# A change to a kernel

A Trainium2 kernel in raw Bass. Each change is traced through the code before it is run; then its result is given, and at the end why.

## The inputs

From the reference program:

~~~python
kernel_name = 'mk_xattn_ffn_d2_seqx_r4_4a5bc8'
~~~

The reference program's inputs, by name, type and shape:

~~~text
x: float32 [4, 512, 256]
ctx_1024: float32 [4, 64, 256]
L0_xattn_tab_g: float32 [256]
L0_xattn_tab_b: float32 [256]
L0_xattn_vid_g: float32 [256]
L0_xattn_vid_b: float32 [256]
L0_xattn_Wq: float32 [256, 768]
L0_xattn_Wk: float32 [256, 768]
L0_xattn_Wv: float32 [256, 768]
L0_xattn_q_g: float32 [768]
L0_xattn_q_b: float32 [768]
L0_xattn_k_g: float32 [768]
L0_xattn_k_b: float32 [768]
L0_xattn_Wo: float32 [768, 256]
L0_xattn_bo: float32 [256]
L0_ffn_w_gate: float32 [1024, 256]
L0_ffn_w_up: float32 [1024, 256]
L0_ffn_w_down: float32 [256, 1024]
L1_xattn_W: float32 [256, 512]
L1_xattn_b: float32 [256]
L1_ffn_Wr: float32 [256, 8]
L1_ffn_Wg: float32 [8, 256, 512]
L1_ffn_Wu: float32 [8, 256, 512]
L1_ffn_Wd: float32 [8, 512, 256]
L1_ffn_Sg: float32 [256, 512]
L1_ffn_Su: float32 [256, 512]
L1_ffn_Sd: float32 [512, 256]
~~~

## The kernel

This version passes the check below. Parts that the changes do not touch are left out, as marked.

~~~python
import concourse.bass as bass
from concourse import mybir
from contextlib import ExitStack
class Steps:
    def __init__(self, sem, per=1, earlier=0):
        self.sem = sem
        self.per = per
        self.earlier = earlier
# ... lines 9 to 15 stand in the diff
                if 0 <= j - lag < count:
                    stage(j - lag, (j - lag) // unroll, (j - lag) % unroll)
# ... lines 18 to 33 stand in the diff
    ALU = mybir.AluOpType
    ACT = mybir.ActivationFunctionType
    X = mybir.AxisListType.X
    P = 128
    B, F, D = x.shape
    LC = ctx_in.shape[1]
    NT = B * F // P
    TB = F // P
    KC = D // P
    INNER = Wq.shape[1]
    DH = 64
    H = INNER // DH
    QC = INNER // P
    CT = B * LC // P
# ... lines 48 to 53 left out
    HI, LO = 0, 1
    E, DE = Wr.shape[1], Sg.shape[1]
# ... lines 56 to 60 left out
    TOP = 2
    NS = (TOP * B * F) // P + E - 1
    YR = 8
    es = ExitStack()
    with es:
# ... lines 66 to 69 left out
        def steps(name, per=1):
            return Steps(sem(name), per)
        waits_passed = sem("waits_passed")
        def wait_apart(engine, sem, value):
            engine.wait_ge(sem, value)
            engine.sem_inc(waits_passed, 1)
# ... lines 76 to 90 left out
        wr = sb("wr", [P, 2, KC, E], f16)
# ... lines 92 to 144 left out
        wl_raw = sb("wl_raw", [P, 2 * D * KC + KC * E], fp32, con2)
# ... lines 146 to 155 left out
        wflat = sb("wflat", [P, (E + 1) * 2 * WIDE + NT * 2 * D - 2 * WIDE], f16)
        wpart = wflat[:, 0:(E + 1) * 2 * WIDE].rearrange("p (g s n) -> p g s n", s=2, n=PART)
        wexp = wflat[:, 0:(E + 1) * 2 * WIDE].rearrange("p (e k s n) -> p e k s n", k=3, s=2, n=PART)
        zrow = wflat[:, E * 2 * WIDE:E * 2 * WIDE + NT * 2 * D].rearrange("p (t n) -> p t n", t=NT)
# ... lines 160 to 165 left out
        logits = sb("logits", [P, NT, E])
        r3 = sb("r3", [P, 5, NT, E])
        r2 = sb("r2", [P, 12, NT])
        r1 = sb("r1", [P, 6, E])
        w8i = sb("w8i", [P, E], i32)
        w8 = sb("w8", [P, E])
        A16 = sb("A16", [P, NT, E], f16)
        idx = sb("idx", [P, 2, NT], i32)
        tile_no = sb("tile_no", [P, NS])
        tcmp = sb("tcmp", [P, NS, E - 1])
        tsum = sb("tsum", [P, NS])
        tile_e = sb("tile_e", [P, NS], i32)
# ... lines 178 to 188 left out
        q_sum, q_mean, q_scale = sem("q_sum"), sem("q_mean"), sem("q_scale")
        Q_y, Q_c, Q_r, Q_w, Q_t, Q_o = (steps(n) for n in ("Q_y", "Q_c", "Q_r", "Q_w", "Q_t", "Q_o"))
        s_part = [sem(f"s_part{i}") for i in range(4)]
        s_const, s_fill, s_fill2, s_late = sem("s_const"), sem("s_fill"), sem("s_fill2"), sem("s_late")
        split_hi, split_lo = steps("split_hi"), steps("split_lo")
# ... lines 194 to 199 left out
        lnb_dve, lnb_pool = steps("lnb_dve"), steps("lnb_pool")
        A_z, A_t, A_f, A_hi, A_lo = steps("A_z", 2), steps("A_t"), steps("A_f", 2), steps("A_hi"), steps("A_lo")
        B_q, B_s, B_r, B_n, B_t, B_hi, B_lo = (steps("B_q"), steps("B_s", 6), steps("B_r"), steps("B_n"),
                                               steps("B_t"), steps("B_hi"), steps("B_lo"))
        C_s, C_m, C_e, C_r, C_p, C_t = (steps("C_s"), steps("C_m", 2), steps("C_e"), steps("C_r", 2),
                                        steps("C_p"), steps("C_t"))
        C_phi, C_plo, C_w, C_x = steps("C_phi"), steps("C_plo"), steps("C_w"), steps("C_x")
        C_b = steps("C_b")
        D_s, D_r, D_z, D_t, D_c, D_g = (steps("D_s", 3), steps("D_r"), steps("D_z", 7), steps("D_t"),
                                        steps("D_c"), steps("D_g"))
        D_a, D_h, D_1, D_2, D_u, D_v, D_y, D_x = (steps("D_a"), steps("D_h", 5), steps("D_1"), steps("D_2"),
                                                  steps("D_u"), steps("D_v"), steps("D_y"), steps("D_x"))
        E_ = {k: steps(f"EF_{k}", per) for k, per in
              (("s", 3), ("r", 1), ("z", 1), ("t", 1), ("hi", 1), ("lo", 1), ("b", 1), ("m", 1), ("x", 1))}
        EF = [E_, {k: Steps(c.sem, c.per, NT) for k, c in E_.items()}]
        s_out = sem("s_out")
        f_row_hi, f_row, f_log = steps("f_row_hi"), steps("f_row"), steps("f_log")
        g_chain, g_pe, g_act = sem("g_chain"), sem("g_pe"), sem("g_act")
        routed = sem("routed")
        s_zero, s_scatter = sem("s_zero"), sem("s_scatter")
        X_m, X_hi, X_lo = steps("X_m"), steps("X_hi"), steps("X_lo")
        x_hi, x_lo = steps("x_hi"), steps("x_lo")
        RUNS = {}
        for n in ("sa", "ex"):
            RUNS[n] = {k: steps(f"{n}_{k}") for k in ("g", "a", "h", "t", "hi", "lo", "y", "o")}
        RUNS["sb"] = {k: Steps(c.sem, 1, NT // 2) for k, c in RUNS["sa"].items()}
        x_t, x_c = steps("x_t"), steps("x_c")
# ... lines 227 to 229 left out
        comb = steps("comb", 2)
        xrows = nc.dram_tensor("xrows", [NS * P, 2 * D], f16, kind="Internal").ap()
        yrows = nc.dram_tensor("yrows", [NS * P, D], fp32, kind="Internal").ap()
# ... lines 233 to 254 left out
        def _(sp):
# ... lines 256 to 261 left out
            for i, w in enumerate((Wk, Wv, Wq, Wo)):
                sp.dma_start(att_w(i).rearrange("p (k n) -> p k n", n=w.shape[1]), rows(w)).then_inc(s_w[i], 16)
            for i, w in enumerate((w_gate, w_up, w_down)):
# ... lines 265 to 267 left out
            parts = [Sg, Su, Sd] + [w[one(e)].rearrange("e h n -> (e h) n") for e in range(E) for w in (Wg, Wu, Wd)]
            for g, w in enumerate(parts):
# ... lines 270 to 274 left out
            def load_rows(t, b, m):
                if not isinstance(t, int) or t >= 4:
# ... lines 277 to 282 left out
            skewed(sp, [(0, load_rows), (6, store_rows)], NS, 4)
# ... lines 284 to 287 left out
            skewed(sp, [(0, store_out)], NT, 2)
            sp.wait_ge(s_out, 16 * NT)
        @block.gpsimd
        def _(pool):
# ... lines 292 to 298 left out
            nc.gpsimd.affine_select(out=ident[:], in_=ident[:], compare_op=ALU.not_equal, fill=1.0,
                                    base=0, pattern=[[-1, P]], channel_multiplier=1).then_inc(s_fill, 1)
# ... lines 301 to 305 left out
            nc.gpsimd.affine_select(out=before16[:], in_=before16[:], compare_op=ALU.is_ge, fill=0.0,
                                    base=-1, pattern=[[1, P]], channel_multiplier=-1).then_inc(s_fill2, 1)
# ... lines 308 to 322 left out
            pool.wait_ge(s_const, 8)
            for k in range(2):
                h = slice(k * DH, (k + 1) * DH)
                if k == 0:
                    pool.wait_ge(k_rstd, CT)
                else:
                    pool.wait_ge(qb_ready, 1)
                nc.gpsimd.tensor_copy(qbm[h, :, k, :],
                                      hvec[h, 1, :].unsqueeze(2).to_broadcast([DH, QC, P])).then_inc(qb_ready, 1)
            pool.wait_ge(qb_ready, 2)
# ... lines 333 to 339 stand in the diff
                nc.gpsimd.tensor_tensor(sm[:, k, :].rearrange("p (h j) -> p h j", j=DH),
                                        sm[:, k, :].rearrange("p (h j) -> p h j", j=DH),
                                        red[:, k, 1, :].unsqueeze(2).to_broadcast([P, H, DH]),
                                        ALU.mult).then_inc(C_p.sem, 1)
                nc.gpsimd.tensor_tensor(xs[:, one(t), :], xs[:, one(t), :], bo_b[:].unsqueeze(1),
# ... lines 345 to 358 stand in the diff
            def x_m(t, b, m):
                pool.wait_ge(s_part[m], 16 * (b + 1))
                nc.gpsimd.tensor_tensor(part_in[:, m, :], part_in[:, m, :], scale_w[:].to_broadcast([P, PART]),
                                        ALU.mult).then_inc(X_m.sem, 1)
            def x_s(t, b, m):
# ... lines 364 to 371 stand in the diff
                def e_b(t, b, m):
                    wait_apart(pool, S["z"].sem, S["z"].upto(t))
                    nc.gpsimd.tensor_tensor(xs[:, one(t), :], xs[:, one(t), :], bias_l1[:, one(b), :],
                                            ALU.add).then_inc(S["b"].sem, 1)
                def f_r(t, b, m):
                    k = m % 2
                    wait_apart(pool, f_row_hi.sem, f_row_hi.upto(t))
# ... lines 379 to 393 stand in the diff
            for t in range(NT):
                for k in range(TOP):
                    nc.gpsimd.indirect_dma_start(xrows, bass.IndirectOffsetOnAxis(idx[:, k, t:t + 1], 0),
                                                 zrow[:, t, :], None).then_inc(s_scatter, 16)
            for i in range(2):
                pool.wait_ge(s_ys[i], 16 * ((NS + 1 - i) // 2))
            pool.wait_ge(x_lo.sem, 3 * (E + 1) - GD)
            for t in range(NT):
                if t >= YR:
                    pool.wait_ge(comb.sem, comb.upto(t - YR))
# ... lines 404 to 407 left out
        def _(dve):
# ... lines 409 to 430 left out
            with dve.Fori(0, NT // 4) as i:
# ... lines 432 to 497 left out
            def a_z(t, b, m):
                if not isinstance(t, int) or t >= 2:
# ... lines 500 to 504 left out
            skewed(dve, [(4, a_lo), (0, a_z)], NT // 2, 2)
# ... lines 506 to 530 left out
            v.tensor_scalar(wsc[:, 4:7], banks(7)[:, 0:3], 1.0 / (FI * D), 1e-5, ALU.mult, ALU.max).then_inc(q_scale, 1)
            dve.wait_ge(q_scale, 1)
            v.reciprocal(wsc[:, 8:11], wsc[:, 4:7]).then_inc(q_scale, 1)
            def b_s(t, b, m):
# ... lines 535 to 539 left out
                v.bn_aggr(mv[:, m, :], st[:, m, :]).then_inc(B_s.sem, 1)
                dve.wait_ge(B_s.sem, B_s.upto(t, 3))
                v.tensor_scalar(small[:, m, 0:1], mv[:, m, 1:2], WS ** -2, EPS, ALU.mult, ALU.add).then_inc(B_s.sem, 1)
            def b_s2(t, b, m):
                dve.wait_ge(B_r.sem, B_r.upto(t))
                v.tensor_scalar(small[:, m, 2:3], small[:, m, 1:2], 1.0 / WS, None, ALU.mult).then_inc(B_s.sem, 1)
                dve.wait_ge(B_s.sem, B_s.upto(t, 5))
                v.scalar_tensor_tensor(small[:, m, 3:4], mv[:, m, 0:1], -1.0, small[:, m, 2:3],
                                       ALU.mult, ALU.mult).then_inc(B_s.sem, 1)
            def b_lo(t, b, m):
                dve.wait_ge(B_hi.sem, B_hi.upto(t))
# ... lines 551 to 557 stand in the diff
                v.tensor_reduce(red[:, k, 0, :], sm[:, k, :].rearrange("p (h j) -> p h j", j=DH), X,
                                ALU.add).then_inc(C_r.sem, 1)
                dve.wait_ge(C_r.sem, C_r.upto(t, 1))
                v.reciprocal(red[:, k, 1, :], red[:, k, 0, :]).then_inc(C_r.sem, 1)
            def c_x(t, b, m):
                dve.wait_ge(C_b.sem, C_b.upto(t))
                dve.wait_ge(C_w.sem, C_w.upto(t))
                v.scalar_tensor_tensor(xs[:, one(t), :], banks(4 + m % 2)[:, 0:D].unsqueeze(1), 1.0 / WS,
                                       xs[:, one(t), :], ALU.mult, ALU.add).then_inc(C_x.sem, 1)
            def c_plo(t, b, m):
                dve.wait_ge(C_phi.sem, C_phi.upto(t))
                v.tensor_tensor(pT[:, m % 2, LO, :], banks(2, 2)[:, 0:INNER], pT[:, m % 2, HI, :], ALU.subtract).then_inc(C_plo.sem, 1)
            def c_m(t, b, m):
                k = m % 2
                dve.wait_ge(C_s.sem, C_s.upto(t))
                S = banks(0, 2)[:, 0:INNER].rearrange("p (h j) -> p h j", j=DH)
                v.tensor_reduce(red[:, k, 0, :], S, X, ALU.max).then_inc(C_m.sem, 1)
                dve.wait_ge(C_m.sem, C_m.upto(t, 1))
# ... lines 576 to 582 stand in the diff
                                       ALU.mult, ALU.add).then_inc(D_x.sem, 1)
            def d_h1(t, b, m):
                dve.wait_ge(D_a.sem, D_a.upto(t))
                if not isinstance(t, int) or t >= 2:
                    dve.wait_ge(D_2.sem, D_2.upto(t - 2))
                v.scalar_tensor_tensor(hh[:, m % 2, :], banks(2, 2), sc0[:, m % 2, 4:5], hg[:], ALU.mult,
                                       ALU.mult).then_inc(D_h.sem, 1)
            def d_h2(t, b, m):
                dve.wait_ge(D_h.sem, D_h.upto(t, 1))
                v.tensor_reduce(sc1[:, m, 0:1], hh[:, m % 2, :], X, ALU.max, apply_absolute_value=True).then_inc(D_h.sem, 1)
            def d_h3(t, b, m):
                dve.wait_ge(D_h.sem, D_h.upto(t, 2))
                v.tensor_scalar(sc1[:, m, 1:2], sc1[:, m, 0:1], 1.0 / 127.0, 1e-5 / 127.0, ALU.mult,
                                ALU.max).then_inc(D_h.sem, 1)
            def d_h4(t, b, m):
                dve.wait_ge(D_h.sem, D_h.upto(t, 3))
                v.reciprocal(sc1[:, m, 2:3], sc1[:, m, 1:2]).then_inc(D_h.sem, 1)
                v.tensor_scalar(sc1[:, m, 3:4], sc1[:, m, 1:2], wsc[:, 6:7], None, ALU.mult).then_inc(D_h.sem, 1)
            def d_z1(t, b, m):
# ... lines 602 to 605 left out
            def d_z2(t, b, m):
                dve.wait_ge(D_z.sem, D_z.upto(t, 1))
                v.tensor_reduce(sc0[:, m % 2, 0:1], xc[:, m % 2, :], X, ALU.max, apply_absolute_value=True).then_inc(D_z.sem, 1)
            def d_z3(t, b, m):
# ... lines 610 to 612 left out
            def d_z4(t, b, m):
# ... lines 614 to 617 left out
            def d_z5(t, b, m):
# ... lines 619 to 621 left out
            def d_z6(t, b, m):
                k = m % 2
                dve.wait_ge(D_z.sem, D_z.upto(t, 6))
                if not isinstance(t, int) or t >= 2:
                    dve.wait_ge(D_t.sem, D_t.upto(t - 2))
                v.tensor_scalar(zq[:, k, :], xc[:, k, :], MAGIC + 127.0, MAGIC, ALU.min, ALU.subtract).then_inc(D_z.sem, 1)
            def layer_stats(S):
                def first(t, b, m):
                    v.bn_stats(st[:, m % 2, 0:6], xs[:, one(t), :]).then_inc(S.sem, 1)
                def second(t, b, m):
                    wait_apart(dve, S.sem, S.upto(t, 1))
                    v.bn_aggr(mv[:, m % 2, :], st[:, m % 2, 0:6]).then_inc(S.sem, 1)
                def third(t, b, m):
                    dve.wait_ge(S.sem, S.upto(t, 2))
                    v.tensor_scalar(small[:, m % 2, 0:1], mv[:, m % 2, 1:2], EPS, None, ALU.add).then_inc(S.sem, 1)
                return first, second, third
# ... lines 638 to 646 stand in the diff
                    v.scalar_tensor_tensor(xs[:, one(t), :], banks(2 + m % 2)[:, 0:D].unsqueeze(1), 1.0 / WS, xs[:, one(t), :],
                                           ALU.mult, ALU.add).then_inc(S["x"].sem, 1)
                def ef_lo(t, b, m):
                    dve.wait_ge(S["hi"].sem, S["hi"].upto(t))
                    v.tensor_tensor(zT[:, LO, :, tile_cols(t)], banks(m % 2)[:, 0:D].rearrange("p (k n) -> p k n", k=KC),
# ... lines 652 to 658 stand in the diff
                                    small[:, k, 1:2], ALU.subtract, ALU.mult).then_inc(S["z"].sem, 1)
                def f_l(t, b, m):
                    dve.wait_ge(S["m"].sem, S["m"].upto(t))
                    v.tensor_scalar(logits[:, one(t), :], banks(2 + m % 2)[:, 0:E].unsqueeze(1), 1.0 / WS, None,
# ... lines 663 to 679 stand in the diff
                ins.then_inc(g_chain, 1)
                dve.wait_ge(g_chain, gn[0])
            def over_e(a):
                return a.unsqueeze(2).to_broadcast([P, NT, E])
            def over_t(a):
                return a.unsqueeze(1).to_broadcast([P, NT, E])
            sh, eq, oh1, oh2, sl = (r3[:, k] for k in range(5))
            m1, b1, m2, b2, zs, e2, rz, p2, w1, w2, sl1, sl2 = (r2[:, k] for k in range(12))
            dve.wait_ge(f_log.sem, NT)
            dve.wait_ge(s_late, 4)
# ... lines 690 to 692 left out
            g(v.tensor_tensor(eq, eq, over_t(w8[:]), ALU.mult))
            g(v.tensor_reduce(b1, eq, X, ALU.max))
            g(v.tensor_tensor(oh1, over_t(w8[:]), over_e(b1), ALU.is_equal))
# ... lines 696 to 698 left out
            g(v.tensor_tensor(eq, eq, over_t(w8[:]), ALU.mult))
            g(v.tensor_reduce(b2, eq, X, ALU.max))
            g(v.tensor_tensor(oh2, over_t(w8[:]), over_e(b2), ALU.is_equal))
# ... lines 702 to 704 left out
            g(v.tensor_scalar(n8, banks(7)[:, NT * E:(NT + 1) * E], 1.0 / P, (P - 1.0) / P - 0.5 + 0.5 / P, ALU.mult, ALU.add))
            g(v.tensor_scalar(n8, n8, MAGIC, None, ALU.add))
            g(v.tensor_scalar(t8, n8, MAGIC, None, ALU.subtract))
            g(v.tensor_tensor_scan(i8, ones[:, 0:E], t8, 0.0, ALU.mult, ALU.add))
            g(v.tensor_tensor(s8, i8, t8, ALU.subtract))
            g(v.tensor_scalar(o8, s8, float(P), None, ALU.mult))
            g(v.tensor_tensor(sl, banks(7)[:, 0:NT * E].rearrange("p (t e) -> p t e", e=E), over_t(o8), ALU.add))
# ... lines 712 to 717 left out
            g(v.tensor_tensor(tcmp[:], tile_no[:].unsqueeze(2).to_broadcast([P, NS, E - 1]),
                              s8[:, 1:E].unsqueeze(1).to_broadcast([P, NS, E - 1]), ALU.is_ge))
            g(v.tensor_reduce(tsum[:], tcmp[:], X, ALU.add))
            v.tensor_copy(tile_e[:], tsum[:]).then_inc(routed, 1)
            def run(R, count, first_tile, experts, more=(), unroll=4):
                d = 1 if experts else 0
                def out_(t, b, m):
                    k = m % 2
                    dve.wait_ge(R["y"].sem, R["y"].upto(t))
                    if experts:
                        if not isinstance(t, int) or t >= 2:
                            dve.wait_ge(s_ys[k], 16 * ((t - k) // 2) if isinstance(t, int) else 16 * (2 * b + (m - k) // 2))
# ... lines 730 to 746 left out
                stages = [(2 + d, out_), (1 + d, lo), (d, h)]
                if experts:
                    stages.append((0, copy_x))
                skewed(dve, stages + list(more), count, unroll)
# ... lines 751 to 755 left out
            for t in range(GS, 3 * (E + 1) - GD):
                split_part(t, t // 4, t % 4)
            run(RUNS["ex"], NS, 0, True)
# ... lines 759 to 780 left out
            skewed(dve, [(0, later(comb_1)), (0, later(comb_2))], NT - YR, YR)
        @block.scalar
        def _(act):
            with nc.allow_non_contiguous_dma(reason="a few short vectors, features onto partitions; the router's rows"):
                for k, vec in enumerate((tab_g, tab_b, vid_g, vid_b)):
                    act.dma_start(vecs[:, k, :], vec.rearrange("(c p) -> p c", p=P)).then_inc(s_tab, 16)
                for k, vec in enumerate((q_g, q_b, k_g, k_b)):
# ... lines 788 to 802 left out
            for i, w in enumerate((wk, wv, wq, wo)):
# ... lines 804 to 813 left out
            act.dma_start(xrows.rearrange("(i p) d -> p i d", p=P),
                          zeros[:].unsqueeze(1).to_broadcast([P, NS, 2 * D])).then_inc(s_zero, 16)
            def a_f(t, b, m):
                act.wait_ge(A_t.sem, A_t.upto(t))
                if not isinstance(t, int) or t >= 2:
# ... lines 819 to 825 left out
            skewed(act, [(3, a_hi), (2, a_f)], NT // 2, 2)
# ... lines 827 to 847 left out
                act.wait_ge(VW_mm, r + 1)
                copy(VW_part(HI, r), banks(4 * (r % 2), 4), 1.0 / WS).then_inc(VS_hi, 1)
            q_bias_high(1)
            def b_n(t, b, m):
                if not isinstance(t, int) or t >= 2:
                    act.wait_ge(B_t.sem, B_t.upto(t - 2))
                act.wait_ge(B_s.sem, B_s.upto(t))
                nc.scalar.activation(nq[:, m, :], banks(2 * m, 2)[:, 0:INNER], ACT.Identity,
                                     bias=small[:, m, 3:4], scale=small[:, m, 2:3]).then_inc(B_n.sem, 1)
            def b_hi(t, b, m):
# ... lines 858 to 864 stand in the diff
                    act.wait_ge(C_w.sem, C_w.upto(t - 2))
                copy(pT[:, m % 2, HI, :], banks(2, 2)[:, 0:INNER]).then_inc(C_phi.sem, 1)
            def c_e(t, b, m):
                act.wait_ge(C_m.sem, C_m.upto(t))
                nc.scalar.activation(sm[:, m % 2, :], sm[:, m % 2, :], ACT.Exp, scale=DH ** -0.5).then_inc(C_e.sem, 1)
            def q_r(t, b, m):
                k = m % 2
                act.wait_ge(Q_c.sem, Q_c.upto(t))
                if not isinstance(t, int) or t >= 2:
                    act.wait_ge(Q_w.sem, Q_w.upto(t - 2))
                nc.scalar.activation(qr[:, k], qy[:, k], ACT.Copy, bias=MAGIC).then_inc(Q_r.sem, 1)
            def q_w(t, b, m):
                k = m % 2
                act.wait_ge(Q_r.sem, Q_r.upto(t))
                if not isinstance(t, int) or t >= 2:
                    act.wait_ge(Q_t.sem, Q_t.upto(t - 2))
                nc.scalar.activation(w16[:, k], qr[:, k], ACT.Copy, bias=-MAGIC).then_inc(Q_w.sem, 1)
            def q_o(t, b, m):
# ... lines 883 to 889 stand in the diff
            def d_a(t, b, m):
                act.wait_ge(D_g.sem, D_g.upto(t))
                nc.scalar.activation(hg[:], banks(0, 2), ACT.Silu, scale=sc0[:, m % 2, 3:4]).then_inc(D_a.sem, 1)
            def d_1(t, b, m):
                act.wait_ge(D_h.sem, D_h.upto(t))
                nc.scalar.activation(hh[:, m % 2, :], hh[:, m % 2, :], ACT.Copy, bias=MAGIC, scale=sc1[:, m, 2:3]).then_inc(D_1.sem, 1)
            def d_q(t, b, m):
                act.wait_ge(D_1.sem, D_1.upto(t))
                if not isinstance(t, int) or t >= 1:
                    act.wait_ge(D_u.sem, D_u.upto(t - 1))
                nc.scalar.activation(hq[:], hh[:, m % 2, :], ACT.Copy, bias=-MAGIC).then_inc(D_2.sem, 1)
            def d_c(t, b, m):
                act.wait_ge(D_t.sem, D_t.upto(t))
                copy(zqT[:, m % 2, :], banks(4 + m % 2).bitcast(f16)[:, 0:D]).then_inc(D_c.sem, 1)
            def x_h(t, b, m):
# ... lines 905 to 923 stand in the diff
            nc.scalar.activation(r3[:, 1], r3[:, 0], ACT.Exp).then_inc(g_act, 1)
            def run(R, count, first_tile, experts, more=()):
                d = 1 if experts else 0
                def hi(t, b, m):
                    k = m % 2
                    act.wait_ge(R["t"].sem, R["t"].upto(t))
                    if not isinstance(t, int) or t >= 2:
                        act.wait_ge(R["y"].sem, R["y"].upto(t - 2))
                    copy(ehT[:, k, HI, :], banks(4 + k)).then_inc(R["hi"].sem, 1)
                def silu(t, b, m):
# ... lines 934 to 936 left out
                skewed(act, [(1 + d, hi), (d, silu)] + list(more), count, 4)
# ... lines 938 to 942 left out
            for t in range(GS, 3 * (E + 1) - GD):
                split_part(t, t // 4, t % 4)
            run(RUNS["ex"], NS, 0, True)
            run(RUNS["sb"], NT // 2, NT // 2, False)
        @block.tensor
        def _(pe):
            def mm(dst, a, w, start=True, stop=True):
                return nc.tensor.matmul(dst, a, w, start=start, stop=stop)
            def product(dst, parts):
                for n, (ah, al, wh, wl) in enumerate(parts):
                    mm(dst, ah, wh, start=(n == 0), stop=False)
                    mm(dst, ah, wl, start=False, stop=False)
                    last = mm(dst, al, wh, start=False, stop=(n == len(parts) - 1))
                return last
            def transposes(dst, src, n, idn):
                for k in range(n):
                    last = nc.tensor.transpose(dst[:, k * P:(k + 1) * P], src[:, k * P:(k + 1) * P], idn[:])
                return last
            pe.wait_ge(s_const, 5)
            pe.wait_ge(ctx_z, CT)
            for c in range(CT):
                for k in range(KC):
                    at = k * CT * P + c * P
                    nc.tensor.transpose(banks(0)[:, at:at + P], z[:, c, k * P:(k + 1) * P], ident[:])
                    last = nc.tensor.transpose(banks(1)[:, at:at + P], cx[:, c, k * P:(k + 1) * P], ident[:])
            last.then_inc(ctx_t, 1)
            def wide(w, hl):
                return w[:, hl, :].rearrange("p (k n) -> p k n", k=KC)
            def project(dst, a_of, w):
                for lo, hi in ((0, BANK), (BANK, INNER)):
                    last = product(dst[:, lo:hi], [(a_of(HI, k), a_of(LO, k), wide(w, HI)[:, k, lo:hi],
                                                    wide(w, LO)[:, k, lo:hi]) for k in range(KC)])
                return last
# ... lines 976 to 981 left out
            for k in range(2 * KC):
                for e in range(KC):
                    last = nc.tensor.transpose(banks(4, 2)[:, k * D + e * P:k * D + (e + 1) * P],
                                               wl_raw[:, e * 2 * D + k * P:e * 2 * D + (k + 1) * P], ident[:])
            last.then_inc(l1_t, 1)
            pe.wait_ge(l1_ready, 4)
            for b in range(B):
                last = product(banks(6, 2)[:, b * D:(b + 1) * D],
                               [(crep[:, HI, k, b, :], crep[:, LO, k, b, :], wl1[:, HI, KC + k, :], wl1[:, LO, KC + k, :])
                                for k in range(KC)])
            last.then_inc(bias_mm, 1)
# ... lines 993 to 998 left out
            for c in range(QC):
                last = product(banks(0, 3)[:, c * CT * P:(c + 1) * CT * P],
                               [(wide(wv, HI)[:, k, c * P:(c + 1) * P], wide(wv, LO)[:, k, c * P:(c + 1) * P],
                                 cTk[:, HI, k, :], cTk[:, LO, k, :]) for k in range(KC)])
            last.then_inc(v_mm, 1)
            def q_bias(r):
                for hd in range(H // 2):
                    h = r * (H // 2) + hd
                    last = mm(banks((5, 4)[r], 3)[:, hd * B * LC:(hd + 1) * B * LC], qbm[:, h // 2, h % 2, :], kf[:, h // 2, :])
                last.then_inc(qb_mm, 1)
# ... lines 1009 to 1011 left out
            def a_t(t, b, m):
                pe.wait_ge(A_z.sem, A_z.upto(t))
                if not isinstance(t, int) or t >= 2:
                    pe.wait_ge(A_f.sem, A_f.upto(t - 2))
                for i in range(2):
                    for k in range(KC):
                        last = nc.tensor.transpose(banks(3 + m)[:, (k * 2 + i) * P:(k * 2 + i + 1) * P],
                                                   za[:, m, i, k * P:(k + 1) * P], ident[:])
                last.then_inc(A_t.sem, 1)
            skewed(pe, [(1, a_t)], NT // 2, 2)
            pe.wait_ge(VK_lo, 2)
            pe.wait_ge(split_lo.sem, 4)
            for r in range(3):
                if r >= 1:
                    pe.wait_ge(VS_lo, r)
                for n in range(8):
                    b, c = divmod(8 * r + n, QC)
                    last = product(banks(4 * (r % 2), 4)[:, n * D:(n + 1) * D],
                                   [(VTbd[:, HI, b, c, :], VTbd[:, LO, b, c, :],
                                     wo[:, HI, c * D:(c + 1) * D], wo[:, LO, c * D:(c + 1) * D])])
                last.then_inc(VW_mm, 1)
# ... lines 1033 to 1035 left out
            mm(banks(7)[:, 0:3], ones[:], wsc[:, 0:3]).then_inc(q_mean, 1)
            pe.wait_ge(split_lo.sem, 3)
            pe.wait_ge(A_lo.sem, NT // 2)
            pe.wait_ge(VS_lo, 5)
            def b_q(t, b, m):
                if not isinstance(t, int) or t >= 2:
                    wait_apart(pe, B_n.sem, B_n.upto(t - 2))
                project(banks(2 * m, 2), lambda hl, k: zT[:, hl, k, tile_cols(t)], wq).then_inc(B_q.sem, 1)
            def b_t(t, b, m):
                pe.wait_ge(B_n.sem, B_n.upto(t))
# ... lines 1046 to 1053 stand in the diff
                product(banks(4 + m % 2)[:, 0:D], [(pT[:, m % 2, HI, c * P:(c + 1) * P], pT[:, m % 2, LO, c * P:(c + 1) * P],
                                                    VW[:, HI, one(b), c, :], VW[:, LO, one(b), c, :])
                                                   for c in range(QC)]).then_inc(C_w.sem, 1)
            def q_t(t, b, m):
                pe.wait_ge(Q_w.sem, Q_w.upto(t))
                if not isinstance(t, int) or t >= 2:
                    pe.wait_ge(Q_o.sem, Q_o.upto(t - 2))
# ... lines 1061 to 1071 stand in the diff
                    mm(banks(0, 2)[:, lo:hi], ones64[:], SB[:, one(b), lo:hi], start=True, stop=False)
                    for c in range(lo // P, hi // P):
                        dst = banks(0, 2)[:, c * P:(c + 1) * P]
                        mm(dst, qT[:, HI, c, tile_cols(t)], Kbd[:, HI, one(b), c, :], start=False, stop=False)
                        mm(dst, qT[:, HI, c, tile_cols(t)], Kbd[:, LO, one(b), c, :], start=False, stop=False)
# ... lines 1077 to 1083 stand in the diff
                pe.wait_ge(D_v.sem, D_v.upto(t))
                if not isinstance(t, int) or t >= 1:
                    pe.wait_ge(D_x.sem, D_x.upto(t - 1))
                for c in range(IC):
                    last = mm(banks(6)[:, 0:D].rearrange("p (k n) -> p k n", n=P), hqT[:, m % 2, c * P:(c + 1) * P], down_T[:, c],
                              start=(c == 0), stop=(c == IC - 1))
                last.then_inc(D_y.sem, 1)
            def d_u(t, b, m):
                pe.wait_ge(D_2.sem, D_2.upto(t))
                if not isinstance(t, int) or t >= 1:
                    pe.wait_ge(D_v.sem, D_v.upto(t - 1))
                transposes(banks(7).bitcast(f16), hq, IC, ident16).then_inc(D_u.sem, 1)
            def d_g(t, b, m):
                pe.wait_ge(D_c.sem, D_c.upto(t))
                if not isinstance(t, int) or t >= 1:
                    pe.wait_ge(D_h.sem, D_h.upto(t - 1, 1))
                for g in range(2):
                    for half in range(FI // BANK):
                        for k in range(KC):
                            last = mm(banks(2 * g + half).rearrange("p (c n) -> p c n", n=P), zqT[:, m % 2, k * P:(k + 1) * P],
                                      gate_up_T[:, g, k, half * BANK // P:(half + 1) * BANK // P],
                                      start=(k == 0), stop=(k == KC - 1))
                last.then_inc(D_g.sem, 1)
            def d_t(t, b, m):
                pe.wait_ge(D_z.sem, D_z.upto(t))
# ... lines 1109 to 1119 stand in the diff
                        wait_apart(pe, S["x"].sem, S["x"].upto(t - 2))
                    product(banks(2 + m % 2)[:, 0:D], [(zT[:, HI, k, tile_cols(t)], zT[:, LO, k, tile_cols(t)],
                                                        wl1[:, HI, k, :], wl1[:, LO, k, :])
# ... lines 1123 to 1139 stand in the diff
            mm(banks(7)[:, 0:NT * E], before16[:], A, start=True, stop=False)
            for k in range(1, NT):
                mm(banks(7)[:, k * E:NT * E], ones16[:], A[:, 0:(NT - k) * E], start=False, stop=(k == NT - 1))
            for k in range(NT):
                last = mm(banks(7)[:, NT * E:(NT + 1) * E], ones16[:], A[:, k * E:(k + 1) * E], start=(k == 0), stop=(k == NT - 1))
            last.then_inc(g_pe, 1)
            def run(R, count, first_tile, experts, a_of):
                d = 1 if experts else 0
                def expert(t):
                    return pe.value_load(tile_e[0:1, one(t)], min_val=0, max_val=E - 1) + 1 if experts else 0
                def down(t, b, m):
# ... lines 1151 to 1153 left out
                    if not isinstance(t, int) or t >= 1:
# ... lines 1155 to 1158 left out
                def turn(t, b, m):
                    k = m % 2
                    pe.wait_ge(R["h"].sem, R["h"].upto(t))
                    if not isinstance(t, int) or t >= 2:
                        pe.wait_ge(R["lo"].sem, R["lo"].upto(t - 2))
                    transposes(banks(4 + k), eh[:, k, :], EC, ident).then_inc(R["t"].sem, 1)
                def gate_up(t, b, m):
# ... lines 1166 to 1169 left out
                    if not isinstance(t, int) or t >= 2:
                        wait_apart(pe, R["h"].sem, R["h"].upto(t - 2))
                    for g in range(2):
                        w = wexp[:, one(e), g].rearrange("p o s (c n) -> p (o s) c n", n=DE)
                        last = product(banks(2 * g + k), [(a_of(t, k, HI, c), a_of(t, k, LO, c), w[:, HI, c, :], w[:, LO, c, :])
                                                          for c in range(KC)])
                    last.then_inc(R["g"].sem, 1)
                def turn_x(t, b, m):
                    pe.wait_ge(s_xg[m], 16 * (b + 1))
                    if not isinstance(t, int) or t >= 1:
# ... lines 1180 to 1186 left out
                stages = [(d, choose("gate_up")), (2 + d, choose("down")), (2 + d, down), (1 + d, turn), (d, gate_up)]
                if experts:
                    stages.append((0, turn_x))
                skewed(pe, stages, count, 4)
# ... lines 1191 to 1193 left out
            pe.wait_ge(x_lo.sem, 3 * (E + 1) - GD)
            pe.wait_ge(routed, 3)
            run(RUNS["ex"], NS, 0, True, lambda t, k, hl, c: xgT[:, k, hl * D + c * P:hl * D + (c + 1) * P])
            pe.wait_ge(RUNS["ex"]["o"].sem, NS)
# ... lines 1198 to 1200 left out
def kernel(**inputs):
# ... lines 1202 to 1207 left out
    for name in _INS:
        a = _np.ascontiguousarray(inputs[name])
        arrays[f"in_{name}_dram"] = a
        args.append(nc.dram_tensor(f"in_{name}_dram", a.shape, _mybir.dt.from_np(a.dtype), kind="ExternalInput").ap())
    for i, (shape, dtype) in enumerate(_OUTS):
        dt = _mybir.dt.from_np(_np.dtype(dtype))
        args.append(nc.dram_tensor(f"out_{i}_dram", shape, dt, kind="ExternalOutput").ap())
# ... lines 1215 to 1217 left out
~~~

## The check

Each version is built for the chip and then run in the instruction-level simulator with its race detector on. The run must end, and the outputs must be finite and agree with the reference within bounds. A version can fail by a data race, a semaphore race, a deadlock, NaN or inf, wrong values, a read of memory that it has not written, or a refusal by the build. The simulator fills memory that was never written with NaN and refuses most reads of bytes that still belong to an earlier tile. The race detector takes semaphore waits and drains, with what follows from them, as order. Queue order serves between TensorE's matmuls and transposes, except in the row-tile case below; on another engine it does not order a compute instruction's write after an earlier compute instruction's read, whatever the distance. It also counts as data races, when nothing orders them, two engines on one PSUM bank and 32-partition quadrant, reads included; two matmuls from different row tiles of one tiling mode into one bank and quadrant; and two Pool instructions in which different Q7 cores both read or both write the same 16 partitions, the cores being counted from each operand's start partition. A wait on an engine's compute instruction covers its earlier compute instructions. Most reads of SBUF or PSUM bytes last written under another tensor's name are refused, padding included.

## Change 1, to the kernel above

~~~diff
--- before.py
+++ after.py
@@ -9,7 +9,27 @@
     def upto(self, tile, step=None):
         return (tile + self.earlier) * self.per + (self.per if step is None else step)
 def skewed(engine, stages, count, unroll):
-    deepest = max(lag for lag, _ in stages)
+    chained(engine, [(0, count, unroll, stages)])
+def chained(engine, phases):
+    before, before_steps = None, 0
+    for n, (overlap_from, count, unroll, stages) in enumerate(phases):
+        step = steps_of(stages, count, unroll)
+        deepest = max(lag for lag, _ in stages)
+        first = max(deepest + 2, before_steps - overlap_from)
+        rounds = max(0, (count - first) // unroll)
+        for j in range(first):
+            if overlap_from + j < before_steps:
+                before(overlap_from + j, None, None)
+            step(j, None, None)
+        if rounds > 0:
+            with engine.Fori(0, rounds) as i:
+                for k in range(unroll):
+                    step(None, first + k, i)
+        steps = count + deepest
+        for j in range(first + rounds * unroll, phases[n + 1][0] if n + 1 < len(phases) else steps):
+            step(j, None, None)
+        before, before_steps = step, steps
+def steps_of(stages, count, unroll):
     def step(j, at, block):
         for lag, stage in stages:
             if at is None:
@@ -18,16 +38,7 @@
             else:
                 tile = at - lag
                 stage(unroll * block + tile, block + tile // unroll, tile % unroll)
-    first = deepest + 2
-    rounds = (count - first) // unroll
-    for j in range(first):
-        step(j, None, None)
-    if rounds > 0:
-        with engine.Fori(0, rounds) as i:
-            for k in range(unroll):
-                step(None, first + k, i)
-    for j in range(first + rounds * unroll, count + deepest):
-        step(j, None, None)
+    return step
 def build(nc, x, ctx_in, tab_g, tab_b, vid_g, vid_b, Wq, Wk, Wv, q_g, q_b, k_g, k_b, Wo, bo,
           w_gate, w_up, w_down, W_l1, b_l1, Wr, Wg, Wu, Wd, Sg, Su, Sd, out):
     fp32, f16, i32 = mybir.dt.float32, mybir.dt.float16, mybir.dt.int32
@@ -333,7 +344,7 @@
             def b_r(t, b, m):
                 pool.wait_ge(B_s.sem, B_s.upto(t, 4))
                 rsqrt(small[:, m, 1:2], small[:, m, 0:1]).then_inc(B_r.sem, 1)
-            skewed(pool, [(0, b_r)], NT, 2)
+            B_stages = [(0, b_r)]
             def c_p(t, b, m):
                 k = m % 2
                 pool.wait_ge(C_r.sem, C_r.upto(t))
@@ -345,14 +356,21 @@
                                         ALU.add).then_inc(C_b.sem, 1)
             def q_y(t, b, m):
                 k = m % 2
+                if isinstance(t, int) and t == 0:
+                    pool.wait_ge(q_scale, 2)
                 if not isinstance(t, int) or t >= 2:
                     wait_apart(pool, Q_r.sem, Q_r.upto(t - 2))
                 nc.gpsimd.tensor_tensor(qy[:, k], ffn_w[:, :, tile_cols(t)], wsc[:, 8:11].unsqueeze(2).to_broadcast([P, 3, P]),
                                         ALU.mult).then_inc(Q_y.sem, 1)
                 wait_apart(pool, Q_y.sem, Q_y.upto(t))
                 nc.gpsimd.tensor_scalar(qy[:, k], qy[:, k], 1.0, -1.0, ALU.min, ALU.max).then_inc(Q_c.sem, 1)
-            pool.wait_ge(q_scale, 2)
-            skewed(pool, [(1, c_p), (1, q_y)], NT, 4)
+            chained(pool, [(0, NT, 2, B_stages), (NT, NT, 4, [(1, c_p), (1, q_y)])])
+            pool.wait_ge(C_x.sem, NT)
+            nc.gpsimd.iota(w8i[:], pattern=[[-1, E]], base=E, channel_multiplier=0).then_inc(s_late, 1)
+            nc.gpsimd.iota(tile_e[:], pattern=[[1, NS]], base=0, channel_multiplier=0).then_inc(s_late, 1)
+            pool.wait_ge(s_late, 2)
+            nc.gpsimd.tensor_copy(w8[:], w8i[:]).then_inc(s_late, 1)
+            nc.gpsimd.tensor_copy(tile_no[:], tile_e[:]).then_inc(s_late, 1)
             def d_r(t, b, m):
                 pool.wait_ge(D_s.sem, D_s.upto(t))
                 rsqrt(small[:, m % 2, 1:2], small[:, m % 2, 0:1]).then_inc(D_r.sem, 1)
@@ -364,8 +382,8 @@
                 wait_apart(pool, X_hi.sem, X_hi.upto(t))
                 nc.gpsimd.tensor_tensor(wpart[:, one(t), LO, :], part_in[:, m, :].unsqueeze(1), wpart[:, one(t), HI, :],
                                         ALU.subtract).then_inc(X_lo.sem, 1)
-            skewed(pool, [(0, d_r), (1, x_m), (3, x_s)], NT, 4)
-            for S in EF:
+            phases = [(0, NT, 4, [(0, d_r), (1, x_m), (3, x_s)])]
+            def layernorm_phase(S):
                 def ef_r(t, b, m):
                     pool.wait_ge(S["s"].sem, S["s"].upto(t))
                     rsqrt(small[:, m % 2, 1:2], small[:, m % 2, 0:1]).then_inc(S["r"].sem, 1)
@@ -379,15 +397,12 @@
                     nc.gpsimd.tensor_tensor(zrow[:, one(t), D:2 * D], z[:, k, :].unsqueeze(1), zrow[:, one(t), 0:D],
                                             ALU.subtract).then_inc(f_row.sem, 1)
                 if S is EF[0]:
-                    skewed(pool, [(1, e_b), (0, ef_r)], NT, 4)
-                    pool.wait_ge(S["x"].sem, NT)
-                    nc.gpsimd.iota(w8i[:], pattern=[[-1, E]], base=E, channel_multiplier=0).then_inc(s_late, 1)
-                    nc.gpsimd.iota(tile_e[:], pattern=[[1, NS]], base=0, channel_multiplier=0).then_inc(s_late, 1)
-                    pool.wait_ge(s_late, 2)
-                    nc.gpsimd.tensor_copy(w8[:], w8i[:]).then_inc(s_late, 1)
-                    nc.gpsimd.tensor_copy(tile_no[:], tile_e[:]).then_inc(s_late, 1)
+                    phases.append((NT + 1, NT, 4, [(1, e_b), (0, ef_r)]))
                 else:
-                    skewed(pool, [(2, f_r), (0, ef_r)], NT, 4)
+                    phases.append((NT, NT, 4, [(2, f_r), (0, ef_r)]))
+            for layer in EF:
+                layernorm_phase(layer)
+            chained(pool, phases)
             pool.wait_ge(f_row.sem, NT)
             pool.wait_ge(routed, 3)
             pool.wait_ge(s_zero, 16)
@@ -551,7 +566,7 @@
                 v.tensor_tensor(qT[:, LO, :, tile_cols(t)],
                                 banks(4 + 2 * m, 2)[:, 0:INNER].rearrange("p (q n) -> p q n", n=P),
                                 qT[:, HI, :, tile_cols(t)], ALU.subtract).then_inc(B_lo.sem, 1)
-            skewed(dve, [(1, b_s), (3, b_lo), (1, b_s2)], NT, 2)
+            B_stages = [(1, b_s), (3, b_lo), (1, b_s2)]
             def c_r(t, b, m):
                 k = m % 2
                 dve.wait_ge(C_e.sem, C_e.upto(t))
@@ -576,7 +591,7 @@
                 v.tensor_tensor(sm[:, k, :].rearrange("p (h j) -> p h j", j=DH), S,
                                 red[:, k, 0, :].unsqueeze(2).to_broadcast([P, H, DH]),
                                 ALU.subtract).then_inc(C_m.sem, 1)
-            skewed(dve, [(4, c_x), (1, c_r), (2, c_plo), (0, c_m)], NT, 4)
+            chained(dve, [(0, NT, 2, B_stages), (NT, NT, 4, [(4, c_x), (1, c_r), (2, c_plo), (0, c_m)])])
             def d_x(t, b, m):
                 dve.wait_ge(D_y.sem, D_y.upto(t))
                 v.scalar_tensor_tensor(xs[:, one(t), :], banks(6)[:, 0:D].unsqueeze(1), sc1[:, m, 3:4], xs[:, one(t), :],
@@ -638,9 +653,9 @@
             dve.wait_ge(C_x.sem, NT)
             dve.wait_ge(Q_r.sem, NT)
             d_s1, d_s2, d_s3 = layer_stats(D_s)
-            skewed(dve, [(1, d_z1), (0, d_s1), (3, d_h1), (1, d_z2), (0, d_s2), (3, d_h2), (1, d_z3), (0, d_s3), (3, d_h3),
-                         (1, d_z4), (3, d_h4), (1, d_z5), (6, d_x), (1, d_z6)], NT, 4)
-            for S in EF:
+            phases = [(0, NT, 4, [(1, d_z1), (0, d_s1), (3, d_h1), (1, d_z2), (0, d_s2), (3, d_h2), (1, d_z3), (0, d_s3), (3, d_h3),
+                         (1, d_z4), (3, d_h4), (1, d_z5), (6, d_x), (1, d_z6)])]
+            def layernorm_phase(S):
                 def ef_x(t, b, m):
                     dve.wait_ge(S["b"].sem, S["b"].upto(t))
                     dve.wait_ge(S["m"].sem, S["m"].upto(t))
@@ -652,7 +667,7 @@
                                     zT[:, HI, :, tile_cols(t)], ALU.subtract).then_inc(S["lo"].sem, 1)
                 def ef_z(t, b, m):
                     k = m % 2
-                    if not isinstance(t, int) or t >= 2:
+                    if not isinstance(t, int) or t >= 2 or S is EF[1]:
                         dve.wait_ge(S["t"].sem, S["t"].upto(t - 2))
                     dve.wait_ge(S["r"].sem, S["r"].upto(t))
                     v.tensor_scalar(z[:, k, :], xs[:, one(t), :].rearrange("p o d -> p (o d)"), mv[:, k, 0:1],
@@ -663,17 +678,21 @@
                                     ALU.mult).then_inc(f_log.sem, 1)
                 def ef_order(z_stage, last):
                     s1, s2, s3 = layer_stats(S["s"])
-                    return [(0, s1), (5, last), (0, s2), (3, ef_lo), (0, s3), (1, z_stage)]
+                    written = D_x if S is EF[0] else EF[0]["x"]
+                    def ready(t, b, m):
+                        wait_apart(dve, written.sem, written.upto(t))
+                    return [(0, ready), (0, s1), (5, last), (0, s2), (3, ef_lo), (0, s3), (1, z_stage)]
                 if S is EF[0]:
-                    dve.wait_ge(D_x.sem, NT)
-                    skewed(dve, ef_order(ef_z, ef_x), NT, 4)
-                    dve.wait_ge(S["x"].sem, NT)
+                    phases.append((NT + 1, NT, 4, ef_order(ef_z, ef_x)))
                 else:
                     def ef_z2(t, b, m):
                         if not isinstance(t, int) or t >= 2:
                             dve.wait_ge(f_row.sem, f_row.upto(t - 2))
                         ef_z(t, b, m)
-                    skewed(dve, ef_order(ef_z2, f_l), NT, 4)
+                    phases.append((NT, NT, 4, ef_order(ef_z2, f_l)))
+            for layer in EF:
+                layernorm_phase(layer)
+            chained(dve, phases)
             gn = [0]
             def g(ins):
                 gn[0] += 1
@@ -858,7 +877,7 @@
                 wait_apart(act, B_t.sem, B_t.upto(t))
                 copy(qT[:, HI, :, tile_cols(t)],
                      banks(4 + 2 * m, 2)[:, 0:INNER].rearrange("p (q n) -> p q n", n=P)).then_inc(B_hi.sem, 1)
-            skewed(act, [(3, b_hi), (1, b_n)], NT, 2)
+            B_stages = [(3, b_hi), (1, b_n)]
             def c_phi(t, b, m):
                 act.wait_ge(C_t.sem, C_t.upto(t))
                 if not isinstance(t, int) or t >= 2:
@@ -883,7 +902,7 @@
                 wait_apart(act, Q_t.sem, Q_t.upto(t))
                 copy(wT[:, :, one(t), :], banks(6 + m % 2).bitcast(f16)[:, 0:3 * P].rearrange(
                     "p (i o n) -> p i o n", i=3, o=1)).then_inc(Q_o.sem, 1)
-            skewed(act, [(2, c_phi), (4, q_o), (3, q_w), (2, q_r), (0, c_e)], NT, 4)
+            chained(act, [(0, NT, 2, B_stages), (NT, NT, 4, [(2, c_phi), (4, q_o), (3, q_w), (2, q_r), (0, c_e)])])
             def d_c2(t, b, m):
                 act.wait_ge(D_u.sem, D_u.upto(t))
                 copy(hqT[:, m % 2, :], banks(7).bitcast(f16)).then_inc(D_v.sem, 1)
@@ -905,19 +924,24 @@
                 wait_apart(act, X_m.sem, X_m.upto(t))
                 copy(wpart[:, one(t), HI, :], part_in[:, m, :].unsqueeze(1)).then_inc(X_hi.sem, 1)
             act.wait_ge(C_x.sem, NT)
-            skewed(act, [(4, d_1), (4, d_q), (5, d_c2), (2, x_h), (2, d_a), (1, d_c)], NT, 4)
-            for S in EF:
+            phases = [(0, NT, 4, [(4, d_1), (4, d_q), (5, d_c2), (2, x_h), (2, d_a), (1, d_c)])]
+            def layernorm_phase(S):
                 def ef_hi(t, b, m):
                     wait_apart(act, S["t"].sem, S["t"].upto(t))
                     copy(zT[:, HI, :, tile_cols(t)],
                          banks(m % 2)[:, 0:D].rearrange("p (k n) -> p k n", k=KC)).then_inc(S["hi"].sem, 1)
                 def f_rh(t, b, m):
+                    if isinstance(t, int) and t == 0:
+                        act.wait_ge(s_zero, 16)
+                        act.wait_ge(EF[0]["b"].sem, NT)
+                    if isinstance(t, int) and t == 2:
+                        act.wait_ge(EF[0]["m"].sem, NT)
                     wait_apart(act, S["z"].sem, S["z"].upto(t))
                     copy(zrow[:, one(t), 0:D], z[:, m % 2, :].unsqueeze(1)).then_inc(f_row_hi.sem, 1)
-                skewed(act, [(2, ef_hi)] + ([] if S is EF[0] else [(1, f_rh)]), NT, 4)
-                if S is EF[0]:
-                    act.wait_ge(S["x"].sem, NT)
-                    act.wait_ge(s_zero, 16)
+                phases.append((NT + 1, NT, 4, [(2, ef_hi)]) if S is EF[0] else (NT, NT, 4, [(2, ef_hi), (1, f_rh)]))
+            for layer in EF:
+                layernorm_phase(layer)
+            chained(act, phases)
             act.wait_ge(g_chain, 10)
             nc.scalar.activation(r2[:, 5], r2[:, 2], ACT.Exp).then_inc(g_act, 1)
             act.wait_ge(g_chain, 13)
@@ -1046,8 +1070,10 @@
                 if not isinstance(t, int) or t >= 2:
                     pe.wait_ge(B_lo.sem, B_lo.upto(t - 2))
                 transposes(banks(4 + 2 * m, 2), nq[:, m, :], QC, ident).then_inc(B_t.sem, 1)
-            skewed(pe, [(3, b_t), (0, b_q)], NT, 2)
+            B_stages = [(3, b_t), (0, b_q)]
             def c_w(t, b, m):
+                if isinstance(t, int) and t == 0:
+                    pe.wait_ge(B_lo.sem, B_lo.upto(NT - 1))
                 wait_apart(pe, C_plo.sem, C_plo.upto(t))
                 if not isinstance(t, int) or t >= 2:
                     wait_apart(pe, C_x.sem, C_x.upto(t - 2))
@@ -1061,11 +1087,18 @@
                 transposes(banks(6 + m % 2).bitcast(f16), w16[:, m % 2].rearrange("p i n -> p (i n)"), 3,
                            ident16).then_inc(Q_t.sem, 1)
             def c_t(t, b, m):
+                if isinstance(t, int) and t == 0:
+                    pe.wait_ge(B_n.sem, B_n.upto(NT - 1))
                 pe.wait_ge(C_p.sem, C_p.upto(t))
                 if not isinstance(t, int) or t >= 1:
                     pe.wait_ge(C_plo.sem, C_plo.upto(t - 1))
                 transposes(banks(2, 2), sm[:, m % 2, :], QC, ident).then_inc(C_t.sem, 1)
             def c_s(t, b, m):
+                if isinstance(t, int) and t == 0:
+                    pe.wait_ge(B_n.sem, B_n.upto(NT - 2))
+                    pe.wait_ge(B_lo.sem, B_lo.upto(3))
+                if isinstance(t, int) and t == 4:
+                    pe.wait_ge(B_lo.sem, B_lo.upto(NT - 1))
                 if not isinstance(t, int) or t >= 1:
                     wait_apart(pe, C_m.sem, C_m.upto(t - 1))
                 for lo, hi in ((0, BANK), (BANK, INNER)):
@@ -1077,7 +1110,7 @@
                         last = mm(dst, qT[:, LO, c, tile_cols(t)], Kbd[:, HI, one(b), c, :], start=False,
                                   stop=(c == hi // P - 1))
                 last.then_inc(C_s.sem, 1)
-            skewed(pe, [(2, c_t), (0, c_s), (4, q_t), (3, c_w)], NT, 4)
+            chained(pe, [(0, NT, 2, B_stages), (NT, NT, 4, [(2, c_t), (0, c_s), (4, q_t), (3, c_w)])])
             pe.wait_ge(C_x.sem, NT)
             pe.wait_ge(Q_o.sem, NT)
             def d_y(t, b, m):
@@ -1109,11 +1142,8 @@
                 if not isinstance(t, int) or t >= 2:
                     pe.wait_ge(D_c.sem, D_c.upto(t - 2))
                 transposes(banks(4 + m % 2).bitcast(f16), zq[:, m % 2, :], KC, ident16).then_inc(D_t.sem, 1)
-            skewed(pe, [(5, d_u), (6, d_y), (2, d_g), (1, d_t)], NT, 4)
-            pe.wait_ge(D_x.sem, NT)
-            for S in EF:
-                if S is EF[1]:
-                    pe.wait_ge(EF[0]["x"].sem, NT)
+            phases = [(0, NT, 4, [(5, d_u), (6, d_y), (2, d_g), (1, d_t)])]
+            def layernorm_phase(S):
                 def e_m(t, b, m):
                     wait_apart(pe, S["lo"].sem, S["lo"].upto(t))
                     if not isinstance(t, int) or t >= 2:
@@ -1123,17 +1153,24 @@
                                                        for k in range(KC)]).then_inc(S["m"].sem, 1)
                 def ef_t(t, b, m):
                     pe.wait_ge(S["z"].sem, S["z"].upto(t))
-                    if not isinstance(t, int) or t >= 2:
+                    if isinstance(t, int) and t == 0 and S is EF[0]:
+                        pe.wait_ge(D_h.sem, D_h.upto(NT - 1, 1))
+                    if not isinstance(t, int) or t >= 2 or S is EF[1]:
                         pe.wait_ge(S["lo"].sem, S["lo"].upto(t - 2))
                     transposes(banks(m % 2), z[:, m % 2, :], KC, ident).then_inc(S["t"].sem, 1)
                 def f_m(t, b, m):
                     wait_apart(pe, S["lo"].sem, S["lo"].upto(t))
+                    if isinstance(t, int) and t < 2:
+                        wait_apart(pe, EF[0]["x"].sem, EF[0]["x"].upto(NT - 2 + t))
                     if not isinstance(t, int) or t >= 2:
                         wait_apart(pe, f_log.sem, f_log.upto(t - 2))
                     product(banks(2 + m % 2)[:, 0:E], [(zT[:, HI, k, tile_cols(t)], zT[:, LO, k, tile_cols(t)],
                                                         wr[:, HI, k, :], wr[:, LO, k, :])
                                                        for k in range(KC)]).then_inc(S["m"].sem, 1)
-                skewed(pe, [(2, ef_t), (4, e_m if S is EF[0] else f_m)], NT, 4)
+                phases.append((NT + 1, NT, 4, [(2, ef_t), (4, e_m)]) if S is EF[0] else (NT, NT, 4, [(2, ef_t), (4, f_m)]))
+            for layer in EF:
+                layernorm_phase(layer)
+            chained(pe, phases)
             pe.wait_ge(g_chain, 13)
             pe.wait_ge(s_fill2, 4)
             A = A16[:].rearrange("p t e -> p (t e)")
~~~

### Trace

1. Hunks in order.
 - `skewed`/`chained`/`steps_of`: the step loop is factored out. Phase n+1 starts at step `overlap_from` of phase n and interleaves with its tail.
 - Pool: B and C are chained and the `q_scale` wait moves into `q_y(0)`. The iotas and copies (`w8i`, `tile_e`, `w8`, `tile_no`, `s_late`) move ahead of D. D, EF0 and EF1 are chained.
 - DVE: B/C chained, D/EF0/EF1 chained. `ready` is new, the bulk waits on `D_x` and `x` go, and `ef_z` in EF1 waits on `t` from tile 0.
 - ACT: the same chaining; `f_rh` gets first-tile waits on `s_zero`, `b` and `m`.
 - PE: the same chaining; new waits in `c_w`, `c_t`, `c_s`, `ef_t`, `f_m` (banks 0 to 7).

2. Sizes. Three rounds of eight in VW give B*QC = 24. `one(b)` with unroll 4 in `c_w` means four tiles per batch. INNER = 768 (QC = 6), D = 256, B = 4 and NT = 16 fit the bank slices.

3. Does `chained` run any step twice or skip one?
 - PE B: deepest 3, first 5, rounds 5, reaches 15, then `range(15, 16)`. C replays before-steps 16..18 in its first 6 steps.
 - PE D: first 8, rounds 2, then step 16. EF0 starts with before-steps 17..21 and first 6, two rounds to 14, then 14 and 15. EF1 takes before-steps 16..19.
 - DVE EF0: first 7, rounds 2, 15, then `range(15, 16)`. ACT D: 7, 15, then 15 and 16; ACT EF0: 4, 16, empty range. Pool D: 5, 13, then 13..16; Pool EF0: 3, 15, 15.
 Each step runs once. `first` is at least `deepest + 2`, so a loop tile is at least 2, and at most `count - 1`.

4. Are the `isinstance(t, int) and t == n` guards always in static steps? `c_s(4)` is step 4 of 6. `c_w(0)` is step 3, `c_t(0)` step 2, `f_m(0)` and `f_m(1)` steps 4 and 5 of 6, `f_rh(2)` step 3 of 4, `q_y(0)` step 1 of 3. All are static.

5. B to C, PSUM. B uses banks 0-1 or 2-3 for `b_q` and 4-5 or 6-7 for `b_t`. `c_s(0)` writes 0-1, last used by tile 14: `B_n.upto(NT - 2)` = 15 covers it, and `b_n` waited for `B_s`, so the bn reads are done. `c_t(0)` writes 2-3 after `B_n` = 16. `c_w(0)` writes bank 4 after `B_lo` = 16, and `q_t(0)` follows the same PE wait. `qT` tiles 0..3 are covered by `B_lo.upto(3)`, the rest by the wait in `c_s(4)`; `b_lo` waits `B_hi`, so HI is covered too.

6. B to C, deadlock? Step 0: PE `b_t(13)` needs `B_n(13)` and `B_lo(11)`, both issued; `c_s(0)` needs `B_n(14)`, from ACT step 15. ACT `b_hi(13)`, `b_n(15)`, then `c_e(0)` needs `C_m(0)`; DVE `b_s(15)`, `b_lo(13)`, `b_s2(15)`, `c_m(0)`. Step 2: PE `b_t(15)`, then `c_t(0)` needs `C_p(0)`, from Pool step 1 after `c_r(0)` at DVE step 1. `c_s(2)` needs only `C_m(1)`. No cycle. `q_scale` reaches 2 before DVE enters B.

7. Moved iotas. Pool waits `C_x` = 16, which DVE reaches without more from Pool. `s_late` still takes four increments, the copies wait for 2, and DVE waits for 4 before `w8` and `tile_no` are read. `tile_e` is later rewritten by DVE behind that wait. Most allocation lines are left out; nothing printed in D writes these names.

8. D to EF0, PSUM. The D tail uses bank 7 (`d_u`), bank 6 (`d_y`, `d_x`) and banks 0..3 for `d_g(15)` at overlapped step 0. `ef_t(0)` at step 2 waits `D_h.upto(NT - 1, 1)`: `d_h1(15)` has read banks 2-3 and itself waited `D_a(15)`, which read 0-1. `e_m(0)` at bank 2 follows.

9. D to EF0, SBUF. Could `s1(0)` overwrite `st`, or `s2(0)` overwrite `mv`, while D still reads? `bn_aggr(14)` was waited for by the third stage. `s2` waits for `s1(0)`, whose completion covers all earlier DVE work, `d_z1` included. Pool's `ef_r(0)` writes `small` after `S["s"]`, which follows the same work. `xs[t]` is read after `ready(t)` waits `D_x.upto(t)`, and `e_b(t)` after `z(t)`.

10. D to EF0, deadlock. DVE step 1: `d_h1(15)` needs `D_a(15)` (ACT step 0) and `D_2(13)` (ACT step 0). `ef_z(0)` needs `r(0)`: Pool step 0 runs `x_s(14)` on `X_hi(14)`, then `ef_r(0)`. PE step 3: `d_y(14)` needs `D_v(14)` (ACT step 2) and `D_x(13)` (DVE step 2). ACT step 2: `d_q(15)` needs `D_u(14)`, PE step 2, before `ef_t(0)`. DVE step 4: `d_x(15)` needs `d_y(15)`, which needs `D_v(15)` at ACT step 3. All advance.

11. EF0 and EF1 share semaphores with `earlier=NT`. Can an EF1 increment stand in for an EF0 one? `z`: EF0 tile 15 at overlapped step 0, EF1 tile 0 at step 1. `t` and `hi`: steps 1 and 2. `lo`: 2 and 3. `m`: 3 and 4. `s` and `r` finish before step 0. One engine issues each in tile order.

12. EF0 to EF1 buffers. `z[:, 0]` is rewritten after `S["t"].upto(-2)` = 15, that is tile 14. `ef_t(0)` writes bank 0 after `lo` = 15, and `lo` waited `hi`. `f_m(0)` and `f_m(1)` write banks 2 and 3 after `x(14)` and `x(15)`. `zT` tile 0 is rewritten by ACT after EF1 `t(0)`, a PE instruction later than `e_m(0)`, which the wait covers. `mv[:, 0]`, last read by `ef_z(14)`, is behind the wait on `s1(0)`.

13. `f_rh(0)` at ACT step 1 waits `b` = 16, from Pool step 0 after `z(15)`. `f_rh(2)` at step 3 waits `m` = 16: PE step 3 `e_m(15)` needs `lo(15)` (DVE step 2, on `hi(15)` from ACT step 1) and `x(13)` (DVE step 2). `z(2)` needs `f_row(0)`, Pool step 2, on `f_row_hi(0)`. No cycle. `zrow` was formerly written after all of `x`; whether `wl1` or another operand lies under tiles 0 and 1 is in left-out lines. The split waits fit such an overlap starting at tile 2.

14. Removed waits: the router still waits `f_log` = NT, the scatter still waits `f_row`, and on DVE `ready(t)` waits for `D_x` and `x` tile by tile. Nothing printed loses its order.

15. Weighing: no fault was found. The riskiest new access is `ef_t(0)` writing bank 0 while D drains, closed by `pe.wait_ge(D_h.sem, D_h.upto(NT - 1, 1))`. The remaining doubt is the left-out aliasing around `zrow` and the buffers used in the overlaps. The forecast is a pass.

Verdict before the run: it passes the check (chance of passing: 83 in 100).

### Result

The version passed the check.

## Why change 1 passed

A near version deadlocked:

~~~text
DeadlockException: Deadlock detected!
simulate(): machine quiescent with 6 timeline(s) still parked — deadlock:
  Core 0: PE waits for DVE, DVE waits for PE.
  The program has branches, so an instruction said to be still to come may never run.
  Core 0: PE is stuck at I-6848 (EventSemaphore, just before kernel.py:977): EF_z (Sem201) is 0 and must be >= 17. DVE I-2390 (TensorScalarPtr, kernel.py:671) would add 1, but comes 1 instruction after I-2389, where DVE is stuck; 23 more instructions would add to it.
[cut]
~~~

From that version to this one:

~~~diff
--- before.py
+++ after.py
@@ -384,5 +384,5 @@
                                         ALU.subtract).then_inc(X_lo.sem, 1)
             phases = [(0, NT, 4, [(0, d_r), (1, x_m), (3, x_s)])]
-            for S in EF:
+            def layernorm_phase(S):
                 def ef_r(t, b, m):
                     pool.wait_ge(S["s"].sem, S["s"].upto(t))
@@ -401,4 +401,6 @@
                 else:
                     phases.append((NT, NT, 4, [(2, f_r), (0, ef_r)]))
+            for layer in EF:
+                layernorm_phase(layer)
             chained(pool, phases)
             pool.wait_ge(f_row.sem, NT)
@@ -654,5 +656,5 @@
             phases = [(0, NT, 4, [(1, d_z1), (0, d_s1), (3, d_h1), (1, d_z2), (0, d_s2), (3, d_h2), (1, d_z3), (0, d_s3), (3, d_h3),
                          (1, d_z4), (3, d_h4), (1, d_z5), (6, d_x), (1, d_z6)])]
-            for S in EF:
+            def layernorm_phase(S):
                 def ef_x(t, b, m):
                     dve.wait_ge(S["b"].sem, S["b"].upto(t))
@@ -689,4 +691,6 @@
                         ef_z(t, b, m)
                     phases.append((NT, NT, 4, ef_order(ef_z2, f_l)))
+            for layer in EF:
+                layernorm_phase(layer)
             chained(dve, phases)
             gn = [0]
@@ -922,5 +926,5 @@
             act.wait_ge(C_x.sem, NT)
             phases = [(0, NT, 4, [(4, d_1), (4, d_q), (5, d_c2), (2, x_h), (2, d_a), (1, d_c)])]
-            for S in EF:
+            def layernorm_phase(S):
                 def ef_hi(t, b, m):
                     wait_apart(act, S["t"].sem, S["t"].upto(t))
@@ -936,4 +940,6 @@
                     copy(zrow[:, one(t), 0:D], z[:, m % 2, :].unsqueeze(1)).then_inc(f_row_hi.sem, 1)
                 phases.append((NT + 1, NT, 4, [(2, ef_hi)]) if S is EF[0] else (NT, NT, 4, [(2, ef_hi), (1, f_rh)]))
+            for layer in EF:
+                layernorm_phase(layer)
             chained(act, phases)
             act.wait_ge(g_chain, 10)
@@ -1138,5 +1144,5 @@
                 transposes(banks(4 + m % 2).bitcast(f16), zq[:, m % 2, :], KC, ident16).then_inc(D_t.sem, 1)
             phases = [(0, NT, 4, [(5, d_u), (6, d_y), (2, d_g), (1, d_t)])]
-            for S in EF:
+            def layernorm_phase(S):
                 def e_m(t, b, m):
                     wait_apart(pe, S["lo"].sem, S["lo"].upto(t))
@@ -1163,4 +1169,6 @@
                                                        for k in range(KC)]).then_inc(S["m"].sem, 1)
                 phases.append((NT + 1, NT, 4, [(2, ef_t), (4, e_m)]) if S is EF[0] else (NT, NT, 4, [(2, ef_t), (4, f_m)]))
+            for layer in EF:
+                layernorm_phase(layer)
             chained(pe, phases)
             pe.wait_ge(g_chain, 13)
~~~

The easiest place to break was Python name binding. `chained(pe, phases)` and its three counterparts run the stages only after both layers have been appended, while `ef_t`, `ef_z`, `ef_r` and `ef_hi` look `S` up when called. `def layernorm_phase(S)`, called by `for layer in EF`, gives each layer its own `S`.

The near version had `for S in EF:` there, with `chained` after the loop. Both phases then saw `S` as `EF[1]`, whose `earlier` is `NT`. In the first layer `ef_t(0)` waits `S["z"].upto(0)` = 0 + 16 + 1 = 17 instead of 1: the message's `EF_z (Sem201) is 0 and must be >= 17`. On DVE, `S is EF[1]` is true at tile 0, so `ef_z(0)` waits `S["t"].upto(-2)` = 15, a count that only `ef_t` stages PE has not reached would raise. The message names DVE waiting for PE, so this is likely I-2389. Neither count can rise.

`ef_order` was called inside the loop, so `written` and the `layer_stats` semaphore were still right there. The old kernel was safe with `for S in EF:` because `skewed` ran each layer inside its own iteration. The deciding rule is Python's late binding, seen in the code and matched by the message. The overlap waits are separate protections; removing them was not run.

On a chip. No chip run of this version is shown, and a pass in the simulator leaves that open.

The trace in hindsight. The forecast was right, but no step asked which `S` the deferred stages see. Steps 8 to 13 assumed the proper layer, so they support the pass only with that unstated premise; steps 3 and 6 do not depend on `S`. Its step ranges and semaphore counts recount correctly.

Step 1 is false in one detail: "first-tile waits on `s_zero`, `b` and `m`". The `m` wait stands under `t == 2`; step 13 has it right.

Step 2 inferred the shapes; the 17 in the message confirms NT = 16. Steps 7 and 13 rested on left-out allocation lines, and "fit such an overlap starting at tile 2" was a guess. The pass settles, for the simulator only, that no race or wrong value arises there.

To carry over. When a change collects stage closures in a loop and runs them after it, check that every name they use whose value changes from layer to layer, here `S`, is bound per layer, here by a function call, and not left to the loop variable.
